# A change to a kernel

A Trainium2 kernel in Tile. Each change is traced through the code before it is run; then its result is given, and at the end why.

## The inputs

From the reference program:

~~~python
kernel_name = 'mk_gnn_ffn_d1_gnn_r16_c94e8f'
~~~

The reference program's inputs, by name, type and shape:

~~~text
x: float32 [3125, 768]
src: int32 [50000]
dst: int32 [50000]
L0_gnn_W1: float32 [768, 768]
L0_gnn_a_src1: float32 [8, 96]
L0_gnn_a_dst1: float32 [8, 96]
L0_gnn_b1: float32 [768]
L0_gnn_W2: float32 [768, 768]
L0_gnn_a_src2: float32 [1, 768]
L0_gnn_a_dst2: float32 [1, 768]
L0_gnn_b2: float32 [768]
L0_ffn_router_w: float32 [8, 768]
L0_ffn_probe_w: float32 [24, 768]
L0_ffn_router_emb: float32 [8, 24]
L0_ffn_fatigue: float32 [8]
L0_ffn_energy: float32 [8]
L0_ffn_w_fast1: float32 [8, 768, 192]
L0_ffn_w_slow1: float32 [8, 768, 192]
L0_ffn_h_fast1: float32 [8, 768, 192]
L0_ffn_m_gate1: float32 [8]
L0_ffn_b1: float32 [8, 192]
L0_ffn_w_fast2: float32 [8, 192, 768]
L0_ffn_w_slow2: float32 [8, 192, 768]
L0_ffn_h_fast2: float32 [8, 192, 768]
L0_ffn_m_gate2: float32 [8]
L0_ffn_b2: float32 [8, 768]
~~~

## The kernel

This version passes the check below. Parts that the changes do not touch are left out, as marked.

~~~python
import math
from contextlib import ExitStack
import numpy as np
import concourse.bass as bass
import concourse.tile as tile
from concourse import mybir
F32 = mybir.dt.float32
F16 = mybir.dt.float16
I32 = mybir.dt.int32
I16 = mybir.dt.int16
AF = mybir.ActivationFunctionType
OP = mybir.AluOpType
AX = mybir.AxisListType
PSUM = bass.MemoryType.PSUM
DRAM = bass.MemoryType.DRAM
N = 3125
C = 768
E = 50000
NT = 25
NP = NT * 128
OFF = 28
EC = 391
GT = 8
NG = 49
NTL = NG * GT
WIN = 64
YW = WIN + 8 * (GT - 1)
H1 = 8
HS = 97 * H1
RW1 = 16 + 2 * HS
RW2 = 16 + 2 * C
# ... lines 32 to 37 stand in the diff
RR = 41
def window(g):
    d = 3 + 46 * math.sqrt((g + 0.5) / NG * (1 - (g + 0.5) / NG))
    lo = max(0, OFF - 2 * math.ceil(d / 2))
    return lo, min(WIN, OFF + 2 * math.ceil((d + 8) / 2))
def constants():
    p = np.arange(128)
    c16 = np.zeros((128, 448 + MT), np.float16)
    c16[:, :128] = np.eye(128)
    c16[:, 128:192] = np.arange(64)
# ... lines 48 to 54 stand in the diff
    c32[:, 137] = p >= OFF
    c32[:, 138] = p < N + OFF - 128 * (NT - 1)
# ... lines 57 to 69 stand in the diff
    nc = tc.nc
    V, A, T, G, SY = nc.vector, nc.scalar, nc.tensor, nc.gpsimd, nc.sync
    es = ExitStack()
    with es:
        per = es.enter_context(tc.tile_pool(name="per", bufs=1))
        dram = es.enter_context(tc.tile_pool(name="dram", bufs=1, space=DRAM))
        pstack = es.enter_context(ExitStack())
        gnn = pstack.enter_context(tc.tile_pool(name="gnn", bufs=1, side="right"))
        qstack = pstack.enter_context(ExitStack())
        g1 = qstack.enter_context(tc.tile_pool(name="g1", bufs=1, side="right"))
        def dtile(name, shape, dt):
            if name in a:
                return a[name]
            return dram.tile(shape, dt, name=name)
# ... lines 84 to 90 stand in the diff
        iota128 = c16[:, 320:448]
        iota56h = c16[:, 448:]
        idf = c32[:, 0:128]
        iota8 = c32[:, 128:136]
        rev128 = c32[:, 136:137]
        vfirst = c32[:, 137:138]
# ... lines 97 to 103 stand in the diff
        def flag(kind=0):
            nflag[kind] += 1
            return flg[:, kind, nflag[kind] - 1:nflag[kind]]
        idx = gnn.tile([128, NTL], I32)
        drel = gnn.tile([128, NTL], F16)
        alall = g1.tile([128, NT, 16], F32)
        almh = g1.tile([128, NT + 1, 2, 16], F16)
        shift = g1.tile([128, 8, 2, 128], F16)
# ... lines 112 to 120 stand in the diff
        rf = per.tile([128, 6, RR], F32)
        lnb = gnn.tile([128, 2], F32)
        def rsqrt_steps(out, var, t, scale, eps=1e-5):
            w = out.shape[1]
            v, y, u = t[:, 0, :w], t[:, 1, :w], t[:, 2, :w]
            V.tensor_scalar(v, var, eps, None, op0=OP.add)
            yield
            V.tensor_scalar(u.bitcast(I32), v.bitcast(I32), 1, None, op0=OP.logical_shift_right)
            yield
            V.tensor_scalar(y.bitcast(I32), u.bitcast(I32), -1.0, float(0x5f3759df), op0=OP.mult, op1=OP.add)
            yield
            for r in range(3):
                V.scalar_tensor_tensor(u, y, -0.5, y, op0=OP.mult, op1=OP.mult)
                yield
                V.tensor_tensor(u, u, v, op=OP.mult)
                yield
                V.scalar_tensor_tensor(y, u, 1.5, y, op0=OP.add, op1=OP.mult)
                yield
            V.tensor_scalar(out, y, scale, None, op0=OP.mult)
            yield
        def rsqrt(*args):
            for _ in rsqrt_steps(*args):
                pass
        steps = []
        def tick(n=1):
            while steps and n > 0:
                try:
                    next(steps[0])
                    n -= 1
                except StopIteration:
                    steps.pop(0)
        def colmax(pool, pp, out, inp, w):
            ps = pp.tile([16, 128], F32, name="misc")
# ... lines 154 to 235 left out
        with ExitStack() as p1:
            one = p1.enter_context(tc.tile_pool(name="p1c", bufs=1))
            sb = p1.enter_context(tc.tile_pool(name="p1", bufs=2))
            pp = p1.enter_context(tc.tile_pool(name="p1p", bufs=1, space=PSUM))
# ... lines 240 to 245 left out
            mv = one.tile([128, NT, 2], F32)
            rs = one.tile([128, NT], F32)
            nm = one.tile([128, NT], F32)
            tn = one.tile([128, 3, 5], F32)
            def stats(i):
                st = sb.tile([128, 2, 6], F32, name="st")
# ... lines 252 to 254 left out
            def scale(i0, i1):
                yield from rsqrt_steps(rs[:, i0:i1], mv[:, i0:i1, 1], tn, 16.0)
                V.scalar_tensor_tensor(nm[:, i0:i1], mv[:, i0:i1, 0], -1.0, rs[:, i0:i1], op0=OP.mult, op1=OP.mult)
# ... lines 258 to 261 left out
                XN[i] = sb.tile([128, C], F32, name="xn")
# ... lines 263 to 266 left out
                XL[i] = sb.tile([128, C], F16, name="xl")
                (V if i < 2 else G).tensor_tensor(XL[i], XN[i], XH[i], op=OP.subtract)
            def transp(i):
                XT[i] = sb.tile([128, 2, 6, 128], F16, name="xT", bufs=4)
                for hl, s in ((0, XH.pop(i)), (1, XL.pop(i))):
                    pt = pp.tile([128, 6, 128], F16, name=f"pt{hl}")
# ... lines 273 to 277 left out
            def stage(src, eng=SY):
                w = sb.tile([128, C], F32, name="w1r", bufs=6)
                eng.dma_start(w[0:src.shape[0]], src)
                return w
# ... lines 282 to 293 left out
            def mm(i):
                PH[i] = ph = pp.tile([128, 1024], F32, name="ph", bufs=2)
                cols = ((0, 512), (512, C + 16 if i >= VL else C))
                for k in range(6):
                    xh, xl = XT[i][:, 0, k, :], XT[i][:, 1, k, :]
# ... lines 299 to 302 left out
            def mm_v():
                PH["v"] = pv = pp.tile([128, VL, 16], F32, name="misc")
                for i in range(VL):
                    for k in range(6):
                        xh, xl = XT[i][:, 0, k, :], XT[i][:, 1, k, :]
# ... lines 308 to 320 left out
            def prep_vf(k):
                w = w1r[k].rearrange("p (h c) -> p h c", h=H1)
                for j in range(2):
                    for h in range(H1):
                        vj = sb.tile([128, 96], F32, name="vj", bufs=4)
                        V.scalar_tensor_tensor(vj, w[:, h], 1.0, av[:, j, 96 * h:96 * h + 96], op0=OP.mult, op1=OP.mult,
                                               accum_out=vf[:, k, j, h:h + 1])
# ... lines 328 to 343 left out
            def prep_w2(k):
# ... lines 345 to 347 left out
                if k > 0:
# ... lines 349 to 352 left out
                    for j in range(2):
                        tm = sb.tile([128, C], F32, name="tm", bufs=1)
                        V.scalar_tensor_tensor(tm, w, 1.0, a2[:, j], op0=OP.mult, op1=OP.mult,
                                               accum_out=v2f[:, k, j:j + 1])
# ... lines 357 to 366 left out
            MW = {}
            S0 = [one.tile([128, 2, C], F32, name=f"s0{j}") for j in range(2)]
            def moe1(e, s):
# ... lines 370 to 374 left out
                r = MW["a", e]
                if s == 1:
                    G.dma_start(r[0], a["h_fast1"][e].rearrange("(k p) c -> p k c", p=128), accum_op=OP.add)
                if s == 2:
                    V.scalar_tensor_tensor(r[0], r[1], mgb[:, 0, e:e + 1], r[0], op0=OP.mult, op1=OP.add)
                    o = MW["ao"] = sb.tile([128, 6, 2, 192], F16, name="o1", bufs=1)
                    A.activation(o[:, :, 0], r[0], AF.Copy, scale=256.0)
                if s == 3:
                    o = MW["ao"]
                    V.scalar_tensor_tensor(o[:, :, 1], r[0], 256.0, o[:, :, 0], op0=OP.mult, op1=OP.subtract,
                                           accum_out=flag())
                if s == 4:
                    SY.dma_start(w1d[e][:, 0:W1W - 192], MW["ao"].rearrange("p k l c -> p (k l c)"))
            def moe2(e, s):
                if s == 0:
                    r = MW["b", e] = [S0[e % 2], sb.tile([128, 2, C], F32, name="s1")]
# ... lines 391 to 394 left out
                r = MW["b", e]
                if s == 1:
                    G.dma_start(r[0][0:96], a["h_fast2"][e].rearrange("(k p) c -> p k c", p=96), accum_op=OP.add)
                if s == 2:
                    V.scalar_tensor_tensor(r[0][0:96], r[1][0:96], mgb[0:96, 1, e:e + 1], r[0][0:96], op0=OP.mult,
                                           op1=OP.add)
                    o = MW["bo"] = sb.tile([97, 2, 2, C], F16, name="o2", bufs=1)
                    A.activation(o[:, :, 0], r[0][0:97], AF.Copy, scale=256.0)
                if s == 3:
                    o = MW["bo"]
# ... lines 405 to 411 stand in the diff
            def moe_bias(q, s):
                if s == 0:
                    for r in (0, 32):
                        SY.dma_start(bt[r:r + 1], a["fb1"][2 * q:2 * q + 2].rearrange("(o e) c -> o e c", o=1))
                else:
                    A.activation(bh, bt, AF.Copy, scale=256.0)
                    V.tensor_copy(br[0:1], bh[0:1])
                    V.scalar_tensor_tensor(br[32:33], bt[32:33], 256.0, bh[32:33], op0=OP.mult, op1=OP.subtract)
                    V.tensor_reduce(flag()[32:33], br[32:33], op=OP.add, axis=AX.XY)
                    SY.dma_start(w1d[2 * q:2 * q + 2].rearrange("e p c -> p e c")[:, :, W1W - 192:], br)
# ... lines 422 to 425 left out
            def router_w(s):
                if s == 0:
                    rw = RWP["w"] = sb.tile([128, C], F32, name="w1r", bufs=6)
                    pw = RWP["p"] = sb.tile([128, C], F32, name="w1r", bufs=6)
                    G.memset(rw[32:64], 2.0 ** -8)
# ... lines 431 to 434 left out
                else:
                    steps.append(router_steps())
            def router_steps():
# ... lines 438 to 442 left out
                V.tensor_reduce(n2[:, 0:1], q, op=OP.add, axis=AX.X)
# ... lines 444 to 453 left out
                pe_jobs.append(lambda: router_pe(0, q))
            def router_pe(s, q):
                rw, pw = RWP["w"], RWP["p"][0:24]
                ps = pp.tile([128, 512], F32, name="misc")
                pv = ps[:, 0:384].rearrange("p (k c) -> p k c", k=6)
                c0 = 384 * (s - 1)
                if s == 0:
                    T.transpose(ps[0:24, 0:8], q, idf[0:8, 0:8])
                elif s < 3:
                    T.matmul(ps[0:8, 0:384], RWP["et"], pw[:, c0:c0 + 384], start=True, stop=True)
                else:
                    for k in range(6):
                        T.transpose(pv[:, k, 0:RR], rw[0:RR, 128 * k:128 * k + 128], idf[0:RR, 0:RR])
                def after():
                    if s == 0:
                        RWP["et"] = one.tile([24, 8], F32, name="et")
                        V.tensor_copy(RWP["et"], ps[0:24, 0:8])
                    elif s < 3:
                        V.tensor_copy(rw[32:40, c0:c0 + 384], ps[0:8, 0:384])
                    else:
                        V.tensor_copy(rf, pv[:, :, 0:RR])
                        A.activation(rwh[:, :, 0], rf, AF.Copy, scale=256.0)
                        V.scalar_tensor_tensor(rwh[:, :, 1], rf, 256.0, rwh[:, :, 0], op0=OP.mult, op1=OP.subtract,
                                               accum_out=flag())
                    if s < 3:
                        pe_jobs.append(lambda: router_pe(s + 1, q))
# ... lines 480 to 497 stand in the diff
            def at(i, f, *args):
                jobs.setdefault(i, []).append((f, args))
            for e in range(8):
                i0 = 1 + 5 * e // 2
                for s in (4, 3, 2, 1, 0):
                    d = s + (s > 1)
                    at(i0 + d, moe1, e, s)
                    at(i0 + d + 1, moe2, e, s)
# ... lines 506 to 514 left out
            at(3, lambda: [SY.dma_start(a2[:, j], bc(a[n], C)) for j, n in enumerate(("a_src2", "a_dst2"))])
            at(2, edges, 0)
            at(6, edges, 1)
            with tc.manual_schedule():
                load_x(0)
                SY.dma_start(c16, a["c16"])
                V.memset(lnb, 0.0)
                A.activation(lnb, lnb, AF.Exp)
                w1r = [stage(a["W1"][128 * k:128 * k + 128, :], A) for k in range(6)]
                load_x(1)
                for j, nm_ in enumerate(("a_src1", "a_dst1")):
# ... lines 526 to 528 left out
                SY.dma_start(c32, a["c32"])
# ... lines 530 to 573 left out
                for i in range(NT + 3):
# ... lines 575 to 617 left out
                    for f, args in sorted(jobs.get(i, []), key=lambda x: -x[1][-1] if x[1] else 0):
# ... lines 619 to 622 left out
                V.tensor_reduce(mx[:, 0:8], alall[:, :, 0:8].rearrange("p i h -> p h i"), op=OP.max, axis=AX.X)
                V.tensor_reduce(mx[:, 8:16], alall[:, :, 0:8].rearrange("p i h -> p h i"), op=OP.min, axis=AX.X)
# ... lines 625 to 629 left out
                V.tensor_scalar(sp, sp, 64.0 * 11.0, None, op0=OP.is_gt)
                V.tensor_reduce(flag(1), sp, op=OP.add, axis=AX.X)
                alm = one.tile([128, NT, 16], F32)
                V.tensor_copy(alm[:, :, 0:8], alall[:, :, 8:16])
                V.tensor_tensor(alm[:, :, 8:16], alall[:, :, 8:16], M1[:, None, 0:8].to_broadcast([128, NT, 8]), op=OP.add)
                V.scalar_tensor_tensor(alm[:, :, 8:16], alm[:, :, 8:16], 0.2, alm[:, :, 8:16], op0=OP.mult, op1=OP.max)
                A.activation(almh[:, 0:NT, 0], alm, AF.Copy)
                V.scalar_tensor_tensor(almh[:, 0:NT, 1], alm, 1.0, almh[:, 0:NT, 0], op0=OP.mult, op1=OP.subtract,
                                       accum_out=flag())
# ... lines 639 to 642 left out
        if upto == 1:
            return
        gstack = es.enter_context(ExitStack())
        gp = gstack.enter_context(tc.tile_pool(name="gp", bufs=1))
        mid = gstack.enter_context(tc.tile_pool(name="mid", bufs=1))
        big = gp.tile([128, 8 * (W1W + W2W)], F16, name="big")
        GB = []
        for j in range(3):
# ... lines 651 to 657 stand in the diff
        rgt = mid.tile([128, 3, NT], F32)
        rse = mid.tile([128, 8], F32)
        al2 = mid.tile([128, NT, 2], F32)
        done = set()
        lock = [False]
        def tiles(b):
            return min(GT, EC - GT * b)
# ... lines 665 to 669 left out
        def pop(q):
            for j, f in enumerate(q):
                need, name = getattr(f, "need", None), getattr(f, "name", None)
                if getattr(f, "xt", False) and lock[0]:
                    continue
                if need is None or need in done or need[1] < 0:
                    q.pop(j)()
                    done.add(name)
                    return True
            return False
        def front(lp, pp, tab, rw, H, moving, sbufs, share=False):
# ... lines 681 to 683 left out
            def gather(b, t):
                G.indirect_dma_start(out=GB[b % 3][:, t, 0:rw].bitcast(I32), out_offset=None, in_=tab,
                                     in_offset=bass.IndirectOffsetOnAxis(ap=idx[:, GT * b + t:GT * b + t + 1], axis=0))
            def oh(b):
                o = OH[b] = lp.tile([128, GT, 64], F16, name="oh")
                V.tensor_tensor(o, iota64[:, None, :].to_broadcast([128, GT, 64]),
# ... lines 690 to 692 left out
            def tr(b):
                ps = pp.tile([128, 512], F32, name="pt")
                pt = ps.bitcast(F16)[:, 0:512].rearrange("p (j c) -> p j c", j=4)
                if share:
                    EE[b] = ps[:, 256:]
                o = OH.pop(b)
                for j in range(GT // 2):
                    T.transpose(pt[:, j, :], o[:, 2 * j:2 * j + 2, :].rearrange("p t d -> p (t d)"), idh)
                OT[b] = lp.tile([128, GT // 2, 128], F16, name="oT")
                A.activation(OT[b], pt, AF.Copy)
# ... lines 703 to 740 left out
        with ExitStack() as l1:
            lp = l1.enter_context(tc.tile_pool(name="l1", bufs=2))
            one = l1.enter_context(tc.tile_pool(name="l1c", bufs=1))
            pp = l1.enter_context(tc.tile_pool(name="l1p", bufs=1, space=PSUM))
# ... lines 745 to 758 left out
            def alx(m):
                ps = pp.tile([128, 512], F32, name="e")
# ... lines 761 to 792 left out
            def flip(i):
                RP[i] = pp.tile([128, 2, 512], F32, name="R")
                for h in range(H1):
                    T.transpose(RP[i][:, h // 4, 97 * (h % 4):97 * (h % 4) + 97], QY[i][:, h].rearrange("p u c -> p (u c)"),
                                idf[0:97, 0:97])
                QY.pop(i)
            bg = []
            def pair(i):
# ... lines 801 to 817 left out
                def d3(j):
                    V.scalar_tensor_tensor(q.t, q.e, 1.0, A2b[:, j], op0=OP.mult, op1=OP.mult,
                                           accum_out=al2[:, i, j:j + 1])
                def d4():
                    V.scalar_tensor_tensor(tb[:, 16 + C:], q.e, 1.0, tb[:, 16:16 + C], op0=OP.mult, op1=OP.subtract,
                                           accum_out=flag())
# ... lines 824 to 831 left out
            with tc.manual_schedule():
# ... lines 833 to 835 left out
                for it in range(-2, NG + 1):
                    on = lambda d: 0 <= it + d < NG
# ... lines 838 to 885 left out
        def drive(gen, bg):
            def run():
                try:
                    bg[next(gen)].append(run)
                except StopIteration:
                    pass
            return run
        LS = []
        for ph in range(2):
# ... lines 895 to 899 left out
            q.ei = mid.tile([128, m], I32, name=f"ei{ph}")
            LS.append(q)
        def lists(one, bank, ph):
            n, m, L = (PA, NT)[ph], (MA, MT - MA)[ph], LS[ph]
# ... lines 904 to 931 left out
            src, dst = 0, 1
            d = 1
            while d < n + 1:
                V.tensor_copy(tot[:, dst, 0:d], tot[:, src, 0:d])
                V.tensor_tensor(tot[:, dst, d:], tot[:, src, d:], tot[:, src, :n + 1 - d], op=OP.add)
                src, dst = dst, 3 - src - dst if src + dst != 3 else 0
# ... lines 938 to 1033 left out
        with ExitStack() as l2a:
            pp = l2a.enter_context(tc.tile_pool(name="l2q", bufs=1, space=PSUM))
# ... lines 1036 to 1052 left out
            V.scalar_tensor_tensor(ah[:, 0:NT, 1], alm, 1.0, ah[:, 0:NT, 0], op0=OP.mult, op1=OP.subtract,
                                   accum_out=flag())
            ps = pp.tile([128, 8, 128], F32)
# ... lines 1056 to 1064 left out
        with ExitStack() as l2:
# ... lines 1066 to 1080 left out
            pp = l2.enter_context(tc.tile_pool(name="l2p", bufs=1, space=PSUM))
# ... lines 1082 to 1088 left out
            def smm2(b, t):
                c0, c1 = window(b)
                if t == 0:
                    Y[b] = pp.tile([128, 2, 512], F32, name="Y", bufs=2)
                    for j in range(2):
                        T.matmul(Y[b][:, j, 0:(4, 3)[j] * YW], zero, c16[:, 0:(4, 3)[j] * YW], start=True, stop=False,
# ... lines 1095 to 1106 left out
            bg = [[], [], [], [], []]
            LG = 3
            Q = {}
            def pair(i):
                q = Q[i] = K()
                def w2mm(k0):
                    if k0 == 0:
                        q.ps = pp.tile([128, 1024], F32, name="X")
                    for k in range(k0, k0 + 3):
                        for j, (y, l) in enumerate(((YH[i], 0), (YH[i], 1), (YL[i], 0))):
                            for n0, n1 in ((0, 512), (512, C)):
                                T.matmul(q.ps[:, n0:n1], y[:, k, :], w2[:, k, l, n0:n1], start=(k == 0 and j == 0),
                                         stop=(k == 5 and j == 2))
                    if k0 == 0:
                        done.add(("half", i))
                    else:
                        bg[1].insert(0, item(x1, ("x1", i), ("ln", i - LG - 2)))
                def x1():
# ... lines 1125 to 1138 stand in the diff
                    for j in range(g, h):
                        bg[1].append(Q[j].ln)
                        bg[1].append(Q[j].lo)
                def ln():
                    q.n = lp.tile([128, C], F32, name="xn", bufs=1)
                    A.activation(q.n, q.x, AF.Identity, scale=rs2[:, i:i + 1], bias=nm2[:, i:i + 1])
                    q.t = lp.tile([128, 2 * C], F16, name="xr")
                    A.activation(q.t[:, 0:C], q.n, AF.Copy)
                def lo():
                    V.tensor_tensor(q.t[:, C:], q.n, q.t[:, 0:C], op=OP.subtract)
                    SY.dma_start(tab3[128 * i:128 * i + 128, :], q.t.bitcast(I32))
                    q.T = lp.tile([128, 12, 128], F16, name="xT")
                    bg[2].append(item(lambda: tr(0), None, None, True))
                    bg[2].append(item(lambda: tr(6), ("tr", i), None, True))
                q.ln, q.lo = item(ln, ("ln", i), ("tr", i - 3)), item(lo, ("lo", i), ("rtr", i - 2))
                def tr(k0):
                    pt = pp.tile([128, 6, 128], F16, name="xt")
                    for k in range(6):
                        T.transpose(pt[:, k, :], q.t[:, 128 * (k0 + k):128 * (k0 + k) + 128], idh)
                    A.activation(q.T[:, k0:k0 + 6], pt, AF.Copy)
                    if k0:
                        bg[4].append(item(rtr, ("rtr", i), None, True))
                def rtr():
                    r = pp.tile([128, 512], F32, name="xt")
                    for k in range(6):
                        for j, (xl, hl) in enumerate(((0, 0), (0, 1), (6, 0))):
                            T.matmul(r[:, 0:RR], q.T[:, k + xl, :], rwh[:, k, hl], start=(k == 0 and j == 0),
                                     stop=(k == 5 and j == 2))
                    A.activation(rt[:, i], r[:, 0:RR], AF.Copy)
                    if i == PA - 1:
                        bg[3].append(drive(first(), bg))
                bg[0].append(item(lambda: w2mm(0), None, ("x1", i - 1)))
                bg[0].append(item(lambda: w2mm(3), ("w2", i), ("half", i)))
            def epi2(u):
# ... lines 1173 to 1180 left out
                if u < NG:
                    y = Y.pop(u)
                    n = lp.tile([128, 7, 64], F32, name="n")
                    for j, k0, k1 in ((0, 0, 4), (1, 4, 7)):
                        yv = y[:, j, 0:(k1 - k0) * YW].rearrange("p (k c) -> p k c", c=YW)
                        V.tensor_tensor(n[:, k0:k1], yv[:, :, 0:64], cy[:, k0:k1], op=OP.add)
                        A.activation(CY[u % 2][:, k0:k1, 0:YW - 64], yv[:, :, 64:], AF.Copy)
# ... lines 1188 to 1190 left out
                lo, hi = OFF if u == 0 else 0, N + OFF - 64 * NG if u == NG else 64
                V.tensor_scalar(rz[:, 0], n[:, 6], 1e-30, None, op0=OP.max)
                V.tensor_reduce(zm[:, u:u + 1], n[:, 6, lo:hi], op=OP.min, axis=AX.X)
                V.reciprocal(rz[:, 1], rz[:, 0])
                yn = lp.tile([128, 6, 64], F32, name="yn", bufs=1)
                V.tensor_tensor(yn, n[:, 0:6], rz[:, 1, None, :].to_broadcast([128, 6, 64]), op=OP.mult)
                A.activation(YH[i][:, :, s], yn, AF.Copy)
                def low():
                    V.scalar_tensor_tensor(YL[i][:, :, s], yn, 1.0, YH[i][:, :, s], op0=OP.mult, op1=OP.subtract,
                                           accum_out=flag())
                    if par == 0:
                        bg[1].insert(0, lambda: V.tensor_tensor(XB[i], XB[i], b2b, op=OP.add))
                    else:
                        pair(i)
                bg[1].insert(0, low)
            q3 = one.tile([128, NT, 24], F32)
            tn3 = one.tile([128, 3, NT], F32)
            gn = route_const(mid, tn3, q3)
# ... lines 1209 to 1220 stand in the diff
                        f.gather(b, t)
                for it in range(-2, NG + 2):
                    on = lambda d: 0 <= it + d < NG
                    def some(k, n):
                        while n > 0 and pop(bg[k]):
                            n -= 1
                    def part(t0, t1):
                        for t in range(t0, t1):
                            if on(0) and t < tiles(it):
# ... lines 1230 to 1237 stand in the diff
                    tick(1)
                    if 0 <= it - 1 <= NG:
                        epi2(it - 1)
                    tick(1)
                    if on(1):
                        f.wb(it + 1)
                    tick(1)
                    if on(2):
                        f.oh(it + 2)
                    if on(1):
                        f.wc(it + 1)
                    tick(1)
                    if on(1):
                        f.build(it + 1)
                    some(0, 1)
                    if on(2):
                        f.tr(it + 2)
# ... lines 1255 to 1267 left out
                    some(3, 1)
                    if on(2):
                        f.ex(it + 2)
                while any(bg) or steps:
                    tick(3)
                    pop_any = [pop(bg[k]) for k in (0, 0, 1, 2, 1, 2, 1, 4, 3)]
                    assert any(pop_any) or steps
            k = one.tile([128, 1], F32)
            V.tensor_reduce(k, zm, op=OP.min, axis=AX.X)
            V.tensor_scalar(flag(1), k, 4.0, None, op0=OP.is_lt)
        if "d_rt" in a:
            SY.dma_start(a["d_rt"], rt)
            SY.dma_start(a["d_al2"], al2)
            SY.dma_start(a["d_flg2"], flg.rearrange("p a b -> p (a b)"))
        if upto == 3:
            return
        pstack.close()
        with ExitStack() as m:
            one = m.enter_context(tc.tile_pool(name="moc", bufs=1))
            sb = m.enter_context(tc.tile_pool(name="mo", bufs=2))
            pp = m.enter_context(tc.tile_pool(name="mop", bufs=1, space=PSUM))
            on16 = one.tile([128, 128], F16)
# ... lines 1290 to 1389 stand in the diff
        bad = per.tile([128, 1], I32)
        with ExitStack() as m:
            one = m.enter_context(tc.tile_pool(name="fl", bufs=1))
            pp = m.enter_context(tc.tile_pool(name="flp", bufs=1, space=PSUM))
            k = one.tile([128, NFL], F32)
            V.tensor_scalar(k, flg[:, 0], -1e30, None, op0=OP.is_gt)
            V.scalar_tensor_tensor(k, flg[:, 0], 1e30, k, op0=OP.is_lt, op1=OP.mult)
            b2 = one.tile([128, 3], F32)
            V.tensor_reduce(b2[:, 0:1], k, op=OP.add, axis=AX.X)
            V.tensor_scalar(b2[:, 0:1], b2[:, 0:1], float(NFL), None, op0=OP.is_lt)
            V.tensor_reduce(b2[:, 1:2], flg[:, 1], op=OP.max, axis=AX.X)
            V.tensor_scalar(b2[:, 1:2], b2[:, 1:2], 0.5, None, op0=OP.is_gt)
            bh = one.tile([128, 1], F16)
            V.tensor_tensor(bh, b2[:, 0:1], b2[:, 1:2], op=OP.add)
            ps = pp.tile([128, 1], F32)
            T.matmul(ps, ones, bh, start=True, stop=True)
            V.tensor_copy(bad, ps)
        bv = nc.values_load(bad[0:1, 0:1], min_val=0, max_val=256)
        with tc.If(bv > 0):
            slow(tc, a, dram, c16, c32, rf, route, rsqrt)
def slow(tc, a, dram, c16, c32, rf, route, rsqrt):
    nc = tc.nc
    V, A, T, G, SY = nc.vector, nc.scalar, nc.tensor, nc.gpsimd, nc.sync
    iota128 = c16[:, 320:448]
    idf = c32[:, 0:128]
    sh = dram.tile([NP, C + 8], F32, name="sh")
    sd = dram.tile([NP, 8], F32, name="sd")
    sv = dram.tile([NP, C], F32, name="sv")
    sx = dram.tile([NP, C], F32, name="sx")
    sn = dram.tile([NP, C], F32, name="sn")
    sr = dram.tile([NP, RR], F32, name="sr")
    sg = dram.tile([NP, 8], F32, name="sg")
# ... lines 1422 to 1424 left out
        SY.dma_start(x, bass.AP(tensor=t.tensor, offset=t.offset, ap=[[0, 128], [1, n]]))
        return x
    def norm(sb, x, scale):
        st = sb.tile([128, 2, 6], F32, name="st")
        V.bn_stats(st[:, 0], x[:, 0:384])
        V.bn_stats(st[:, 1], x[:, 384:768])
        mv = sb.tile([128, 2], F32, name="mv")
        V.bn_aggr(mv, st)
        tn = sb.tile([128, 3, 1], F32, name="tn")
        rs = sb.tile([128, 1], F32, name="rs")
# ... lines 1435 to 1438 left out
    def transposed(sb, pp, x):
        pt = pp.tile([128, 8, 128], F32, name="pt")
        for k in range(6):
            T.transpose(pt[:, k], x[:, 128 * k:128 * k + 128], idf)
        xT = sb.tile([128, 6, 128], F32, name="xT")
        V.tensor_copy(xT, pt[:, 0:6])
        return xT
    def project(src, W, As, Ad, H, ln):
        with ExitStack() as m:
            one = m.enter_context(tc.tile_pool(name="so", bufs=1))
            sb = m.enter_context(tc.tile_pool(name="ss", bufs=1))
            pp = m.enter_context(tc.tile_pool(name="sp", bufs=1, space=PSUM))
# ... lines 1451 to 1453 left out
            with tc.For_i(0, NT, 1) as i:
# ... lines 1455 to 1457 left out
                xT = transposed(sb, pp, n)
# ... lines 1459 to 1473 left out
    def gat(H, bias, last):
        D = C // H
        with ExitStack() as m:
            one = m.enter_context(tc.tile_pool(name="so", bufs=1))
            sb = m.enter_context(tc.tile_pool(name="ss", bufs=1))
            pp = m.enter_context(tc.tile_pool(name="sp", bufs=1, space=PSUM))
# ... lines 1480 to 1484 left out
            with tc.For_i(0, NT, 1) as b:
# ... lines 1486 to 1488 left out
                with tc.For_i(0, EC, 1) as t:
# ... lines 1490 to 1540 left out
                    ps = pp.tile([128, 1024], F32, name="ps")
# ... lines 1542 to 1572 left out
    with ExitStack() as m:
        one = m.enter_context(tc.tile_pool(name="so", bufs=1))
        sb = m.enter_context(tc.tile_pool(name="ss", bufs=1))
        pp = m.enter_context(tc.tile_pool(name="sp", bufs=1, space=PSUM))
        rf256 = one.tile([128, 6, RR], F32)
        V.tensor_scalar(rf256, rf, 256.0, None, op0=OP.mult)
        with tc.For_i(0, NT, 1) as i:
# ... lines 1580 to 1583 left out
            xT = transposed(sb, pp, n)
# ... lines 1585 to 1590 left out
        rt = one.tile([128, NT, RR], F32)
# ... lines 1592 to 1596 left out
        V.tensor_tensor(ge, ge, q, op=OP.add)
        SY.dma_start(sg.rearrange("(i p) c -> p i c", p=128), ge)
    with ExitStack() as m:
        one = m.enter_context(tc.tile_pool(name="so", bufs=1))
        sb = m.enter_context(tc.tile_pool(name="ss", bufs=1))
        pp = m.enter_context(tc.tile_pool(name="sp", bufs=1, space=PSUM))
# ... lines 1603 to 1617 left out
        with tc.For_i(0, NT, 1) as i:
# ... lines 1619 to 1625 left out
            xT = transposed(sb, pp, n)
            for e in range(8):
                hp = pp.tile([96, 2, 256], F32, name="hp")
# ... lines 1629 to 1635 left out
                yp = pp.tile([128, 1024], F32, name="yp")
# ... lines 1637 to 1683 left out
~~~

## The check

Each version is built for the chip and then run in the instruction-level simulator with its race detector on. The run must end, and the outputs must be finite and agree with the reference within bounds. A version can fail by a data race, a semaphore race, a deadlock, NaN or inf, wrong values, a read of memory that it has not written, or a refusal by the build. The simulator fills memory that was never written with NaN and refuses most reads of bytes that still belong to an earlier tile. Tile gives a tile its slot at its first write; tiles of one tag take their slots in the order in which the code first writes them, while other ready work may be reordered; a deadlock over slots is found when the kernel is built.

## Change 1, to the kernel above

~~~diff
--- before.py
+++ after.py
@@ -32,6 +32,7 @@
 GW = RW1 + 32
 MT = 56
 PA = 15
+LT = 21
 MA = -(-(2 * (128 * PA - OFF) - 8 * 127) // 128)
 W1W = 6 * 2 * 192 + 192
 W2W = 4 * C
@@ -48,7 +49,7 @@
     c16[:, 192:320] = p[:, None] < p[None, :]
     c16[:, 320:448] = p
     c16[:, 448:] = np.arange(MT)
-    c32 = np.zeros((128, 139 + MT + NT + 3 * NTL), np.float32)
+    c32 = np.zeros((128, 139 + MT + NT), np.float32)
     c32[:, :128] = np.eye(128)
     c32[:, 128:136] = np.arange(8)
     c32[:, 136] = 128 - p
@@ -57,13 +58,13 @@
     c32[:, 139:139 + MT] = np.arange(MT)
     c32[:, 139 + MT:139 + MT + NT] = 31 - np.arange(NT)
     w = np.repeat(np.array([window(g) for g in range(NG)]), GT, axis=0)
-    b = 139 + MT + NT
-    c32[:, b:b + NTL] = 8 * np.arange(NTL) - OFF
-    c32[:, b + NTL:b + 2 * NTL] = w[:, 0]
-    c32[:, b + 2 * NTL:] = w[:, 1] - 1
+    ce = np.zeros((128, 3 * NTL), np.float32)
+    ce[:, :NTL] = 8 * np.arange(NTL) - OFF
+    ce[:, NTL:2 * NTL] = w[:, 0]
+    ce[:, 2 * NTL:] = w[:, 1] - 1
     j, s, q, d = np.meshgrid(np.arange(8), np.arange(2), np.arange(2), np.arange(64), indexing="ij")
     shift = ((16 * j + 8 * q + d - 128 * s).reshape(1, -1) == p[:, None]).astype(np.float16)
-    return {"c16": c16, "c32": c32, "shift": shift}
+    return {"c16": c16, "c32": c32, "ce": ce, "shift": shift}
 class K:
     pass
 def build(tc, a, upto=99):
@@ -84,7 +85,7 @@
         tab1 = dtile("tab1", [NP, RW1 // 2], I32)
         tab2 = dtile("tab2", [NP, RW2 // 2], I32)
         c16 = per.tile([128, 448 + MT], F16)
-        c32 = per.tile([128, 139 + MT + NT + 3 * NTL], F32)
+        c32 = per.tile([128, 139 + MT + NT], F32)
         idh = c16[:, 0:128]
         iota64 = c16[:, 128:192]
         tril = c16[:, 192:320]
@@ -97,7 +98,6 @@
         vlast = c32[:, 138:139]
         iota56 = c32[:, 139:139 + MT]
         rev25 = c32[:, 139 + MT:139 + MT + NT]
-        base, wlo, whi = (c32[:, 139 + MT + NT + NTL * j:139 + MT + NT + NTL * j + NTL] for j in range(3))
         NFL = 256
         flg = per.tile([128, 2, NFL], F32)
         nflag = [0, 0]
@@ -112,9 +112,9 @@
         A2b = g1.tile([128, 2, C], F32)
         ones = per.tile([128, 128], F16)
         zero = gnn.tile([128, 128], F16)
-        rwh = gnn.tile([128, 6, 2, RR], F16)
+        rwh = per.tile([128, 6, 2, RR], F16)
         w1d = dram.tile([8, 128, W1W], F16, name="w1d")
-        w2d = dram.tile([8, 97, W2W], F16, name="w2d")
+        w2d = dram.tile([8, 512, C], F16, name="w2d")
         w2b = dram.tile([6, 128, 2 * C], F16, name="w2b")
         v2d = dram.tile([2, C], F32, name="v2d")
         tab3 = dtile("tab3", [NP, C], I32)
@@ -405,7 +405,11 @@
                     V.scalar_tensor_tensor(o[:, :, 1], r[0][0:97], 256.0, o[:, :, 0], op0=OP.mult, op1=OP.subtract,
                                            accum_out=flag()[0:97])
                 if s == 4:
-                    SY.dma_start(w2d[e], MW["bo"].rearrange("p k l c -> p (k l c)"))
+                    o = MW["bo"]
+                    for l in range(2):
+                        SY.dma_start(w2d[e, 192 * l:192 * l + 192].rearrange("(k p) c -> p k c", p=96), o[0:96, :, l])
+                    SY.dma_start(w2d[e, 384:448], o[32:96, 1, 0])
+                    SY.dma_start(w2d[e, 448:450].rearrange("(o l) c -> o l c", o=1), o[96:97, 0])
             bt = one.tile([64, 2, 192], F32)
             bh = one.tile([64, 2, 192], F16)
             br = one.tile([128, 2, 192], F16)
@@ -480,18 +484,20 @@
                 after_pe.append(after)
             dst = one.tile([128, NTL], I32)
             dstf = one.tile([128, NTL], F32)
+            ce = one.tile([128, 3, NTL], F32)
             def edges(s):
                 if s == 0:
                     SY.dma_start(dst, a["dst"])
+                    SY.dma_start(ce.rearrange("p a b -> p (a b)"), a["ce"])
                     SY.dma_start(idx, a["src"])
                     SY.dma_start(shift.rearrange("p a b c -> p (a b c)"), a["shift"])
                 else:
                     V.tensor_scalar(idx, idx, float(OFF), None, op0=OP.add)
                     V.tensor_copy(dstf, dst)
-                    V.tensor_tensor(dstf, dstf, base, op=OP.subtract)
+                    V.tensor_tensor(dstf, dstf, ce[:, 0], op=OP.subtract)
                     V.tensor_copy(drel, dstf)
                     d2 = one.tile([128, NTL], F32, name="d2")
-                    for j, (w, o) in enumerate(((wlo, OP.is_lt), (whi, OP.is_gt))):
+                    for j, (w, o) in enumerate(((ce[:, 1], OP.is_lt), (ce[:, 2], OP.is_gt))):
                         V.tensor_tensor(d2, dstf, w, op=o)
                         V.tensor_reduce(flag(1), d2, op=OP.max, axis=AX.X)
             jobs = {}
@@ -651,7 +657,7 @@
             g = big[:, j * GT * GW:(j + 1) * GT * GW].rearrange("p (t c) -> p t c", t=GT)
             G.memset(g[:, :, RW1:], 0.0)
             GB.append(g)
-        w2s = big[0:97, 0:8 * W2W].rearrange("p (e c) -> p e c", e=8)
+        w2s = big[:, 0:8 * W2W].rearrange("p (e k c) -> p e k c", e=8, k=4)
         w1s = big[:, 8 * W2W:].rearrange("p (e c) -> p e c", e=8)
         rt = mid.tile([128, NT, RR], F32)
         roh = mid.tile([128, 2, NT, 8], F32)
@@ -1125,14 +1131,15 @@
                     q.x = lp.tile([128, C], F32, name="x1", bufs=LG + 2)
                     V.scalar_tensor_tensor(q.x, q.ps[:, 0:C], 2.0 ** -14, XB.pop(i), op0=OP.mult, op1=OP.add)
                     SY.dma_start(out[128 * i:128 * i + 128, :], q.x)
-                    bg[1].append(stats)
+                    if i < LT:
+                        bg[1].append(stats)
                 def stats():
                     st = lp.tile([128, 2, 6], F32, name="st")
                     V.bn_stats(st[:, 0], q.x[:, 0:384])
                     V.bn_stats(st[:, 1], q.x[:, 384:768])
                     V.bn_aggr(mv2[:, i], st)
-                    if (i % LG == LG - 1 and i < 21) or i > 20:
-                        steps.append(scale(i // LG * LG if i < 21 else i, i + 1))
+                    if i % LG == LG - 1:
+                        steps.append(scale(i // LG * LG, i + 1))
                 def scale(g, h):
                     yield from rsqrt_steps(rs2[:, g:h], mv2[:, g:h, 1], tn2, 16.0)
                     V.scalar_tensor_tensor(nm2[:, g:h], mv2[:, g:h, 0], -1.0, rs2[:, g:h], op0=OP.mult, op1=OP.mult)
@@ -1209,12 +1216,15 @@
             def first():
                 yield from route_part(one, rt, gn, tn3, q3, roh, rgt, 0, PA)
                 yield from lists(one, lambda: pp.tile([128, 512], F32, name="xt"), 0)
-            def last():
-                for e, w in [(0, 1), (5, 2), (6, 2), (7, 2)] + [(e, 1) for e in range(1, 8)] + [(e, 2) for e in range(5)]:
+            def load_w(*todo):
+                for w, e in todo:
                     if w == 1:
                         G.dma_start(w1s[:, e], w1d[e])
                     else:
-                        G.dma_start(w2s[:, e], w2d[e])
+                        G.dma_start(w2s[:, e, 0:3], w2d[e, 0:384].rearrange("(k p) c -> p k c", p=128))
+                        G.dma_start(w2s[0:66, e, 3], w2d[e, 384:450])
+            loads = {NG - 2: [(2, 5), (2, 6)], NG - 1: [(1, 0), (1, 1), (2, 7), (1, 2)],
+                     NG: [(2, 0), (2, 1), (1, 3), (2, 2), (1, 4), (2, 3), (1, 5), (2, 4), (1, 6), (1, 7)]}
             with tc.manual_schedule():
                 for b in range(3):
                     for t in range(tiles(b)):
@@ -1230,8 +1240,7 @@
                                 smm2(it, t)
                             if on(3) and t < tiles(it + 3):
                                 f.gather(it + 3, t)
-                    if it == NG:
-                        last()
+                    load_w(*loads.get(it, []))
                     part(0, GT)
                     if on(1):
                         f.wa(it + 1)
@@ -1290,100 +1299,152 @@
             G.memset(on16, 0.0)
             G.memset(on16[0:1], 16.0)
             G.memset(on16[32:33], 16.0)
-            HT, S1 = [], []
+            H3 = []
             for j in range(2):
-                h = one.tile([97, 2, 2, 128], F16, name=f"HT{j}")
-                G.memset(h, 0.0)
-                G.memset(h[96:97, 0, 0], 64.0)
-                HT.append(h)
-            for j in range(3):
-                h = one.tile([128, W1W + 32], F16, name=f"S1{j}")
-                G.memset(h[:, W1W:], 0.0)
-                S1.append(h)
+                x = one.tile([128, 640], F16, name=f"H3{j}")
+                G.memset(x[:, 576:], 0.0)
+                G.memset(x[:, 576:578], 64.0)
+                H3.append(x)
             yp = pp.tile([128, 2, C], F32, name="yp")
             q3 = one.tile([128, NT, 24], F32)
             tn3 = one.tile([128, 3, NT], F32)
-            XG, S2, XT2 = {}, {}, {}
+            XG, S1, S2, XT2, HP, HT, REG = {}, {}, {}, {}, {}, {}, {}
             def lst(t):
                 return (LS[0], t, 128 * PA) if t < MA else (LS[1], t - MA, NP)
             def gather(t):
                 L, u, R = lst(t)
-                XG[t] = sb.tile([128, 2 * C], F16, name="xg", bufs=7)
+                XG[t] = sb.tile([128, 2 * C], F16, name="xg", bufs=4)
                 G.indirect_dma_start(out=XG[t].bitcast(I32), out_offset=None, in_=tab3[0:R],
                                      in_offset=bass.IndirectOffsetOnAxis(ap=L.idg[:, u:u + 1], axis=0))
-            def stage(t):
+            def stage1(t):
                 L, u, R = lst(t)
-                S2[t] = sb.tile([97, W2W], F16, name="s2", bufs=4)
-                r = V.value_load(L.ei[0:1, u:u + 1], min_val=0, max_val=7)
-                V.tensor_copy(S1[t % 3][:, 0:W1W], w1s[:, bass.ds(r, 1), :].rearrange("p a b -> p (a b)"))
-                V.tensor_copy(S2[t], w2s[:, bass.ds(r, 1), :].rearrange("p a b -> p (a b)"))
+                REG[t] = V.value_load(L.ei[0:1, u:u + 1], min_val=0, max_val=7)
+                S1[t] = sb.tile([128, W1W], F16, name="s1")
+                V.tensor_copy(S1[t], w1s[:, bass.ds(REG[t], 1), :].rearrange("p a b -> p (a b)"))
+            def stage2(t):
+                S2[t] = sb.tile([128, 4, C], F16, name="s2", bufs=3)
+                V.tensor_copy(S2[t].rearrange("p k c -> p (k c)"),
+                              w2s[:, bass.ds(REG.pop(t), 1)].rearrange("p a k c -> p (a k c)"))
+            def flip(dst, src):
+                pt = pp.tile([128, 16, 128], F16, name="pt")
+                for k in range(12):
+                    T.transpose(pt[:, k + (2 if k > 5 else 0), :], src[:, 128 * k:128 * k + 128], idh)
+                A.activation(dst[:, 0:6], pt[:, 0:6], AF.Copy)
+                A.activation(dst[:, 6:12], pt[:, 8:14], AF.Copy)
             def tr(t):
-                pt = pp.tile([128, 16, 128], F16, name="pt")
-                xg = XG.pop(t)
-                for k in range(12):
-                    T.transpose(pt[:, k + (2 if k > 5 else 0), :], xg[:, 128 * k:128 * k + 128], idh)
                 XT2[t] = sb.tile([128, 12, 128], F16, name="xT")
-                A.activation(XT2[t][:, 0:6], pt[:, 0:6], AF.Copy)
-                A.activation(XT2[t][:, 6:12], pt[:, 8:14], AF.Copy)
+                flip(XT2[t], XG.pop(t))
             def mm1(t):
-                hp = pp.tile([128, 2, 256], F32, name="hp", bufs=2)
-                s1, xT = S1[t % 3], XT2.pop(t)
-                for c in range(2):
-                    for k in range(6):
-                        for j, (hl, xl) in enumerate(((0, 0), (0, 6), (1, 0))):
-                            o = (2 * k + hl) * 192 + 96 * c
-                            T.matmul(hp[:, c, 0:128], s1[:, o:o + 128], xT[:, k + xl, :], start=(k == 0 and j == 0),
-                                     stop=False)
-                    o = 12 * 192 + 96 * c
-                    T.matmul(hp[:, c, 0:128], s1[:, o:o + 128], on16, start=False, stop=True)
-                rl = sb.tile([96, 2, 128], F32, name="rl")
-                A.activation(rl, hp[0:96, :, 0:128], AF.Relu, scale=2.0 ** -9)
-                hq = sb.tile([96, 2, 128], F32, name="hq")
+                HP[t] = pp.tile([128, 512], F32, name="hp", bufs=2)
+                hp, s1, xT = HP[t][:, 0:192], S1.pop(t), XT2.pop(t)
+                for k in range(6):
+                    for j, (xl, hl) in enumerate(((0, 0), (0, 1), (6, 0))):
+                        o = (2 * k + hl) * 192
+                        T.matmul(hp, xT[:, k + xl, :], s1[:, o:o + 192], start=(k == 0 and j == 0), stop=False)
+                T.matmul(hp, on16, s1[:, 12 * 192:], start=False, stop=True)
+            def act(t):
+                rl = sb.tile([128, 192], F32, name="rl")
+                A.activation(rl, HP[t][:, 0:192], AF.Relu, scale=2.0 ** -9)
+                hq = sb.tile([128, 192], F32, name="hq")
                 V.tensor_tensor(hq, rl, rl, op=OP.mult)
-                ht = HT[t % 2]
-                A.activation(ht[0:96, 0], hq, AF.Copy)
-                V.scalar_tensor_tensor(ht[0:96, 1], hq, 1.0, ht[0:96, 0], op0=OP.mult, op1=OP.subtract,
-                                       accum_out=flag()[0:96])
+                h3 = H3[t % 2]
+                A.activation(h3[:, 0:384].rearrange("p (l c) -> p l c", l=2), hq[:, None, :].to_broadcast([128, 2, 192]), AF.Copy,
+                             accum_out=flag())
+                G.tensor_tensor(h3[:, 384:576], hq, h3[:, 0:192], op=OP.subtract)
+            def htr(t):
+                ps = HP.pop(t).bitcast(F16)[:, 384:].rearrange("p (k c) -> p k c", k=5)
+                for k in range(5):
+                    T.transpose(ps[:, k, :], H3[t % 2][:, 128 * k:128 * k + 128], idh)
+                HT[t] = sb.tile([128, 5, 128], F16, name="ht")
+                A.activation(HT[t], ps, AF.Copy)
             def mm2(t):
                 L, u, R = lst(t)
-                y, ht, s2 = yp[:, t % 2], HT[t % 2], S2.pop(t)
+                y, ht, s2 = yp[:, t % 2], HT.pop(t), S2.pop(t)
                 cs = ((0, 512), (512, C)) if t % 2 == 0 else ((0, 256), (256, C))
-                for c in range(2):
-                    for j, (hl, wl) in enumerate(((0, 0), (0, 1), (1, 0))):
-                        for n0, n1 in cs:
-                            o = (2 * c + wl) * C
-                            T.matmul(y[:, n0:n1], ht[:, hl, c, :], s2[:, o + n0:o + n1], start=(c == 0 and j == 0),
-                                     stop=(c == 1 and j == 2))
-                ys = sb.tile([128, C], F32, name="ys", bufs=4)
+                for j, (k, w, r) in enumerate(((0, 0, 128), (1, 1, 128), (2, 2, 128), (3, 0, 128), (4, 3, 66))):
+                    for n0, n1 in cs:
+                        T.matmul(y[:, n0:n1], ht[0:r, k, :], s2[0:r, w, n0:n1], start=(j == 0), stop=(j == 4))
+                ys = sb.tile([128, C], F32, name="ys")
                 A.activation(ys, y, AF.Copy, scale=L.gs[:, u:u + 1])
                 G.indirect_dma_start(out=out[0:R], out_offset=bass.IndirectOffsetOnAxis(ap=L.idm[:, u:u + 1], axis=0),
                                      in_=ys, in_offset=None, compute_op=OP.add, bounds_check=R - 1, oob_is_err=False)
+            mv = one.tile([128, NT - LT, 2], F32)
+            rs = one.tile([128, NT - LT], F32)
+            nm = one.tile([128, NT - LT], F32)
+            tn = one.tile([128, 3, NT - LT], F32)
+            def norm_tail():
+                X = []
+                for j in range(NT - LT):
+                    x = sb.tile([128, C], F32, name="xl", bufs=NT - LT)
+                    SY.dma_start(x, out[128 * (LT + j):128 * (LT + j) + 128, :])
+                    X.append(x)
+                yield 3
+                for j in range(NT - LT):
+                    st = sb.tile([128, 2, 6], F32, name="st")
+                    V.bn_stats(st[:, 0], X[j][:, 0:384])
+                    V.bn_stats(st[:, 1], X[j][:, 384:768])
+                    V.bn_aggr(mv[:, j], st)
+                    yield 3
+                for _ in rsqrt_steps(rs, mv[:, :, 1], tn, 16.0):
+                    yield 2
+                V.scalar_tensor_tensor(nm, mv[:, :, 0], -1.0, rs, op0=OP.mult, op1=OP.mult)
+                yield 3
+                for j in range(NT - LT):
+                    n = sb.tile([128, C], F32, name="xn", bufs=1)
+                    A.activation(n, X[j], AF.Identity, scale=rs[:, j:j + 1], bias=nm[:, j:j + 1])
+                    t = sb.tile([128, 2 * C], F16, name="xr", bufs=1)
+                    A.activation(t[:, 0:C], n, AF.Copy)
+                    yield 3
+                    V.tensor_tensor(t[:, C:], n, t[:, 0:C], op=OP.subtract)
+                    i = LT + j
+                    SY.dma_start(tab3[128 * i:128 * i + 128, :], t.bitcast(I32))
+                    yield 3
+                    xT = sb.tile([128, 12, 128], F16, name="xTt", bufs=1)
+                    flip(xT, t)
+                    yield 3
+                    r = pp.tile([128, 512], F32, name="rt")
+                    for k in range(6):
+                        for j2, (xl, hl) in enumerate(((0, 0), (0, 1), (6, 0))):
+                            T.matmul(r[:, 0:RR], xT[:, k + xl, :], rwh[:, k, hl], start=(k == 0 and j2 == 0),
+                                     stop=(k == 5 and j2 == 2))
+                    A.activation(rt[:, i], r[:, 0:RR], AF.Copy)
+                    yield 3
             def second():
+                yield from norm_tail()
                 yield from route_part(one, rt, gn, tn3, q3, roh, rgt, PA, NT)
                 yield from lists(one, lambda: pp.tile([128, 512], F32, name="rt"), 1)
             with tc.manual_schedule():
-                bg = [[], [], [], [], []]
-                bg[3].append(drive(second(), bg))
+                gen = second()
+                todo = [True]
+                def more(n):
+                    while n > 0 and todo:
+                        n -= 1
+                        try:
+                            while next(gen) == 2 and n % 1:
+                                pass
+                        except StopIteration:
+                            todo.clear()
                 for t in range(-6, MT):
                     on = lambda d: 0 <= t + d < MT
-                    def more(n):
-                        for _ in range(n):
-                            for k in (4, 3):
-                                if bg[k]:
-                                    bg[k].pop(0)()
-                                    break
                     if on(6):
                         if t + 6 == MA:
                             more(1000)
                         gather(t + 6)
+                    if on(3):
+                        stage1(t + 3)
+                    if on(3):
+                        tr(t + 3)
+                    if t > -3:
+                        more(2)
                     if on(2):
-                        tr(t + 2)
+                        mm1(t + 2)
+                        act(t + 2)
                     if on(1):
-                        mm1(t + 1)
+                        htr(t + 1)
+                    if on(1):
+                        stage2(t + 1)
                     if on(0):
                         mm2(t)
-                    if on(3):
-                        stage(t + 3)
                     if t > -3:
                         more(2)
         gstack.close()
~~~

### Trace

1. The diff in its order.
   - New `LT = 21`. `c32` loses 3*NTL = 1176 columns, which become DRAM input `ce` and a p1c tile `ce`.
   - `rwh` moves from `gnn` to `per`.
   - `w2d` becomes [8,512,C], and `moe2` step 4 writes it with five DMAs.
   - `edges` reads `ce`.
   - `w2s` becomes [128, e, 4, C].
   - Layer 2 does `stats` only for i < 21, and the scale groups change.
   - `load_w` replaces `last` and starts at it = NG-2.
   - The MoE block is rewritten: H3, S1, S2, HP, HT tiles, new matmul orientation, `norm_tail`, `more`.

2. `ce` columns. Host `ce[:, :NTL]` is the base, then lo, then hi-1, the same values as before. `edges(0)` at step 2 loads all 1176 columns, and `edges(1)` at step 6 reads `ce[:, 0]`, `ce[:, 1]`, `ce[:, 2]`. No printed line still uses `base`, `wlo` or `whi`. The binding of `a["ce"]` lies outside the printed lines. In phase 1 c32 falls by 4704 bytes and ce adds 4704, so space is level.

3. Do the `w2d` rows match what is loaded? For l = 0, `o[0:96, :, 0]` is [96,2,C] into rows 0..191 as (k p); l = 1 fills 192..383. `o[32:96, 1, 0]` holds hidden rows 128..191 of the high part and goes to 384..447. `o[96:97, 0]` is [1,2,C], bias high and low, to rows 448 and 449. `load_w` reads 0:384 and 384:450, so rows 450..511 are never read. This closes.

4. Contents of `w2s[:, e]`.
   - Slot 0: high 0..127.
   - Slot 1: high 128..191, then low 0..63.
   - Slot 2: low 64..191.
   - Slot 3: high 128..191 on partitions 0..63, biases on 64 and 65.
   - H3 columns: 0:192 hi, 192:384 hi, 384:576 lo, 576 and 577 equal 64, rest 0.
   - Transposed blocks: 0 = hi 0..127; 1 = hi 128..191 with hi 0..63; 2 = hi 64..191; 3 = lo 0..127; 4 = lo 128..191 with 64, 64.
   - The pairs (0,0),(1,1),(2,2),(3,0),(4,3 with 66 rows) give hi*Whi, hi*Wlo, lo*Whi and 64*(bias hi + bias lo), each term once. The old form had the same terms.

5. `stage2` copies all 128 partitions of slot 3, while `load_w` fills only 66. Is partition 66..127 unwritten? `w2s` spans columns 0..24575 of `big`; GW = 1600, so the three GB buffers span 38400. Each was filled on all 128 partitions by gathers, plus the memset from RW1 up. It is the same tile `big`, so those bytes are written and owned. The stale values reach S2 but the matmul reads `s2[0:66, 3]`. Whether stale row heads hold f32 halves that look like fp16 NaN is in left-out lines; nothing printed consumes them.

6. Do early loads overwrite a GB still needed?
   - it = 47: smm2 uses GB[2], 48 will use GB[0], GB[1] (12800..25599) last served 46. Loads (2,5) and (2,6) cover 15360..21503, inside GB[1].
   - it = 48: GB[0] is in use. (1,0),(1,1),(1,2) cover 24576..32063, and (2,7) 21504..24575, in GB[1] and GB[2].
   - it = 49: the rest. `gather(it + 3)` is off from 46 on.

   The list covers all 16 pairs. Tile supplies the waits for earlier readers.

7. Layer 2 tail. x1(24) needs ("ln", 19); ln exists for 0..20. Scale groups end at 2, 5, ..., 20, so 18..20 is completed. x tiles 21..24 are released by their output DMA. `first()` still fires at i = 14. No queued item needs a missing name.

8. MoE rotation.
   - XG has 4 buffers: gather(t+6) replaces t+2, whose `tr` was in the previous trip.
   - xT, 2: tr(t+3) replaces t+1, consumed by mm1 a trip earlier. s1, 2: likewise.
   - HP, 2: mm1(t+2) replaces t, whose `htr` was a trip earlier; H3 likewise. HT, 2 and S2, 3 are ample.
   - First trips: t = -3 does stage1(0) and tr(0); t = -2 mm1(0), act(0); t = -1 htr(0), stage2(0); t = 0 mm2(0). At t = 55 only mm2 runs.
   - A REG value lives two trips, so about three are held.

9. PSUM. yp takes 6144 B = 3 banks, pt 2, hp 2, rt 1: eight. In `htr`, fp16 columns 384..1023 are bytes 768..2047 of the bank, beyond hp bytes 0..767. The transposes clear the bank's bits, per the Trainium skill's PSUM page, but the hp group has stopped and act(t) came earlier. Runs are even and 4-byte aligned. In yp bank 1, group t ends before group t+1 starts.

10. mm1 now has tokens on partitions: lhsT `xT` [128,128], rhs `s1` [128,192], with pairs x hi*W hi, x hi*W lo, x lo*W hi. Bias: `on16` rows 0 and 32 times `s1[:, 2304:2496]`. This is the transpose of the former result. In `act`, ScalarE reads a zero-step broadcast with fp32 `accum_out`; the skill's ScalarE page allows an accumulator output. GpSimd subtracts SBUF operands only. The flag is still one per t, 56 in all.

11. `norm_tail` reads `out` rows 2688..3199. Scatters for t < MA = 22 touch `out[0:1920]`, and gathers read `tab3[0:1920]`, while the tail writes tab3 from row 2688. These ranges are disjoint. At t = 16, `more(1000)` runs before gather(22). `n % 1` is always 0, so the inner loop takes one `next` per count. norm_tail has about 35 yields. The left-out yields of `route_part` and `lists` would have to exceed roughly 1000 to matter. ei of list 1 is first read at t = 19.

12. Lifetimes in the tail: `rwh` and `idh` are in `per`, rt in `mid`, open until `gstack.close()`. `gnn` is closed but not read. The "xl" tag has four slots for four held X. "rt" PSUM is used by one generator in sequence. tn [128,3,4] fits w = 4.

13. Space in the MoE phase. Before: about 17216 + 68608 = 85824 B. After: H3 2560, xg 12288, s1 9984, s2 18432, xT 6144, rl and hq 3072, ht 2560, ys 6144, xl 12288, xn, xr, xTt 9216, small 256: about 82944. `per` also shrinks by 3720. No growth.

14. Weighing: the layouts, rotations, banks and ranges all close. The riskiest new access is the full-width S2 copy over partitions 66..127 of slot 3, closed by earlier gathers into `big` and by `s2[0:r, ...]` with r = 66. Next is the tail's overlap with scatters, closed by `R` = 1920 against row 2688. The remaining doubt is in unseen lines. The forecast is that the version passes.

Verdict before the run: it passes the check (chance of passing: 77 in 100).

### Result

The version produced NaN or inf.

~~~text
NonfiniteError: big_2757 has 1 nan elements, 0.00025431315104166663%
~~~

## Trying a fix

The one NaN is 0.000254313% of 393216 (128*3072) elements: stage2's copy of one expert's w2s. Step 5 named the stale f32 halves in slot 3, partitions 66..127, but missed that this copy reads them. Zeroing partitions 64..127 before load_w's 66-row DMA covers every expert before stage2 can read its slot.

~~~diff
--- before.py
+++ after.py
@@ -1223,4 +1223,5 @@
                     else:
                         G.dma_start(w2s[:, e, 0:3], w2d[e, 0:384].rearrange("(k p) c -> p k c", p=128))
+                        G.memset(w2s[64:128, e, 3], 0.0)
                         G.dma_start(w2s[0:66, e, 3], w2d[e, 384:450])
             loads = {NG - 2: [(2, 5), (2, 6)], NG - 1: [(1, 0), (1, 1), (2, 7), (1, 2)],
~~~

Every byte that stage2 copies from slot 3 is now a weight, a bias or zero. The DMA rewrites partitions 64 and 65 after the memset, an order that Tile enforces. The memset waits only for earlier readers of the same GB bytes, as the DMA already did, and takes no space. The remaining risk is a second fault in the rewritten MoE block, whose left-out helpers cannot be checked. Chance of passing: 79 in 100.

The patched version passed the check.

The pass bears out the cause, and the patch cures the fault: no stale word is copied. It was not run on a chip. Step 5 wrote "The stale values reach S2", so it had seen the read. The "f32 halves" are only likely. The memset waits for more than "only" readers: earlier writers too. The last DMA of each load into `w2s` now waits for a memset; the loads into `w1s` have none.

## Why change 1 failed

The check fails a version for NaN or inf, and the message shows that a source operand's elements are counted, used later or not. Before the change `w2s[:, e]` was loaded on all 97 partitions that `stage` copied. On a chip only the checker's objection would be missing: the failing version's copy would carry the NaN into S2, but the matmul takes `s2[0:r, w, n0:n1]` with r = 66, so no result uses it (not run).

The trace in hindsight. Step 5 went wrong. It asked about partitions 66..127 and saw that the stale values reach S2, then closed with "nothing printed consumes them" and deferred to left-out lines. It took a NaN to matter only when a matmul uses it, yet the `tensor_copy` is itself a consumer. The printed lines sufficed to see the danger: the gather writes through `.bitcast(I32)`, `tab1` and `tab2` are declared I32, `big` is F16, and `w2s[0:66, e, 3]` stops at 66. Step 14 repeated the closure, although it ranked this access as the riskiest.

Step 1 also miscounted: `moe2` step 4 issues four DMAs into `w2d`, two in the loop over `l` and two after it, not five. This has no bearing on the failure.

No step visited the guarded debug store `SY.dma_start(a["d_rt"], rt)`. With `stats` limited to `i < LT`, columns 21..24 of `rt` are, by the printed lines, written only later, by `norm_tail`. The patched version leaves that store as it was; narrowing both sides to the first `LT` columns should mend it, though the shape of `a["d_rt"]` is not printed. It is a separate matter from this message.

To carry over. When a reused buffer is only partly reloaded and an engine instruction then reads more of it than was reloaded, check every element that the instruction reads for stale bit patterns that are NaN in the dtype it reads them as, even where no later result uses them.
